# A change to a kernel

A Trainium2 kernel in Tile for eight cores. Each change is traced through the code before it is run; then its result is given, and at the end why.

## The inputs

From the reference program:

~~~python
kernel_name = 'mk_sandwich_d1_jaxref_r4_a225a8'
_drawn_inputs = setup_float32
def setup_float32(seed: int=0):
    np.random.seed(seed)
    _w = jnp.asarray
    def _L0_attn_setup():
        import jax, jax.numpy as jnp
        import numpy as np
        import math
        B, N, D, H = (8, 1024, 256, 16)
        DH = D // H
        key = jax.random.key(0)
        k1, k2, k3, k4 = jax.random.split(key, 4)
        s = 1.0 / math.sqrt(D)
        return {'x': jax.random.normal(k1, (B, N, D), dtype=jnp.float32), 'Wqk': jax.random.normal(k2, (D, D), dtype=jnp.float32) * s, 'Wv': jax.random.normal(k3, (D, D), dtype=jnp.float32) * s, 'Wo': jax.random.normal(k4, (D, D), dtype=jnp.float32) * s, 'tau': jnp.ones((H, 1, 1), dtype=jnp.float32)}
    _L0_attn_in = _L0_attn_setup()
    def _L0_ffn_setup():
        import jax, jax.numpy as jnp
        import numpy as np
        import math
        D_MODEL = 256
        D_FF = 1024
        NUM_EXPERTS = 8
        NUM_SHARED = 1
        E_ROUTED = NUM_EXPERTS - NUM_SHARED
        TOP_K = 2
        CAP_FACTOR = 1.25
        B, S = (4, 512)
        T = B * S
        CAPACITY = math.ceil(CAP_FACTOR * T * TOP_K / E_ROUTED)
        SHARED_SCALE = 1.0
        def _layernorm(x, g, b, eps=1e-05):
            mu = jnp.mean(x, axis=-1, keepdims=True)
            var = jnp.mean((x - mu) ** 2, axis=-1, keepdims=True)
            return (x - mu) * jax.lax.rsqrt(var + eps) * g + b
        key = jax.random.key(0)
        ks = jax.random.split(key, 10)
        s = 0.02
        return {'x': jax.random.normal(ks[0], (B, S, D_MODEL), dtype=jnp.float32), 'ln_g': jnp.ones((D_MODEL,), jnp.float32), 'ln_b': jnp.zeros((D_MODEL,), jnp.float32), 'Wr': jax.random.normal(ks[1], (D_MODEL, E_ROUTED), jnp.float32) * s, 'W1': jax.random.normal(ks[2], (E_ROUTED, D_MODEL, D_FF), jnp.float32) * s, 'W3': jax.random.normal(ks[3], (E_ROUTED, D_MODEL, D_FF), jnp.float32) * s, 'W2': jax.random.normal(ks[4], (E_ROUTED, D_FF, D_MODEL), jnp.float32) * s, 'W1s': jax.random.normal(ks[5], (D_MODEL, D_FF), jnp.float32) * s, 'W3s': jax.random.normal(ks[6], (D_MODEL, D_FF), jnp.float32) * s, 'W2s': jax.random.normal(ks[7], (D_FF, D_MODEL), jnp.float32) * s}
    _L0_ffn_in = _L0_ffn_setup()
    _d = {'L0_attn_x': _L0_attn_in['x'], 'L0_attn_Wqk': _L0_attn_in['Wqk'], 'L0_attn_Wv': _L0_attn_in['Wv'], 'L0_attn_Wo': _L0_attn_in['Wo'], 'L0_attn_tau': _L0_attn_in['tau'], 'L0_ffn_ln_g': _L0_ffn_in['ln_g'], 'L0_ffn_ln_b': _L0_ffn_in['ln_b'], 'L0_ffn_Wr': _L0_ffn_in['Wr'], 'L0_ffn_W1': _L0_ffn_in['W1'], 'L0_ffn_W3': _L0_ffn_in['W3'], 'L0_ffn_W2': _L0_ffn_in['W2'], 'L0_ffn_W1s': _L0_ffn_in['W1s'], 'L0_ffn_W3s': _L0_ffn_in['W3s'], 'L0_ffn_W2s': _L0_ffn_in['W2s']}
    _x0 = _d['L0_attn_x']
    _d['L0_attn_x'] = jax.random.normal(jax.random.fold_in(jax.random.key(0), 1), (4, 2048, 256), dtype=_x0.dtype)
    del _x0
    return _d
def setup_float32(seed=0):
    import zlib
    import numpy as np
    out = dict(_drawn_inputs(seed))
    spreads = {'L0_attn_tau': (1.0, 0.2), 'L0_ffn_ln_g': (1.0, 0.2), 'L0_ffn_ln_b': (0.0, 0.1)}
    factors = {}
    for name, (base, spread) in spreads.items():
        noise = np.random.default_rng([zlib.crc32(name.encode()), seed]).standard_normal(out[name].shape)
        drawn = base * np.exp(spread * noise) if base else spread * noise
        out[name] = jnp.asarray(drawn.astype(out[name].dtype))
    for name, factor in factors.items():
        out[name] = (out[name] * factor).astype(out[name].dtype)
    return out
def setup_inputs():
    return {k: jnp.asarray(v).astype(jnp.bfloat16) for k, v in setup_float32(0).items()}
~~~

## The kernel

This version passes the check below.

~~~python
import math
import numpy as np
import ml_dtypes
from concourse import mybir, bass
from concourse.libnrt import PhysicalAddress, get_dma_mask_from_physical, logical_to_physical_core_id
from concourse.kernels.custom_comms.operand import DstId, remote_transfer
BF = mybir.dt.bfloat16
F32 = mybir.dt.float32
ALU = mybir.AluOpType
ACT = mybir.ActivationFunctionType
AX = mybir.AxisListType
ENG = mybir.EngineType
NT = 8
E = 7
CAP = 732
EPS = 1e-5
ROW = 264
BIG = 16384
NONE = 8192
SLOTS = 128
PRE = 4
C2 = NT * E
def input_shard_spec():
    return {}
def _consts():
    bf = ml_dtypes.bfloat16
    I = np.eye(128, dtype=np.float32)
    J = np.ones((128, 128), np.float32)
    p = np.arange(128)
    tri = np.triu(J, 1)
    W = np.zeros((8, 128, 8, 128), np.float32)
    for pid in range(8):
        for r in range(8):
            W[pid, :, r] = tri - J + (I if r < pid else 0.0)
    cb = np.concatenate([I, -J / 256, I - J / 256, -J / 256, tri, J, p[:, None] // 16 == p[None, :] // 16, -BIG * I, tri - J + 1025 * I, -8 * J], axis=1).astype(bf)
    same = 0.5 * (p[:, None] // 16 == p[None, :] // 16).astype(np.float32)
    mask8 = (p[:, None] // 16 == np.arange(8)[None, :]).astype(np.float32)
    d16 = (p[:, None] % 16 == np.arange(16)[None, :]).astype(np.float32)
    rank = np.broadcast_to(np.arange(E, 0, -1, dtype=np.float32), (128, E))
    eps = np.broadcast_to(np.array([EPS, EPS * EPS, -0.5, -0.5], np.float32), (128, 4))
    cf = np.concatenate([same, mask8, d16, rank, eps, p[:, None] + 1.0], axis=1).astype(np.float32)
    return W.astype(bf).reshape(8, 128, 1024), cb, cf
def kernel(tc, ins, outs):
    nc = tc.nc
    V, G, A_, PE = nc.vector, nc.gpsimd, nc.scalar, nc.tensor
    x = ins["L0_attn_x"]
    out = outs[0]
    Wd, cbd, cfd = _consts()
    Wd = nc.inline_tensor(Wd, name="prefix_w")
    cbd = nc.inline_tensor(cbd, name="const_bf")
    cfd = nc.inline_tensor(cfd, name="const_f")
    A_.preload_act_table_set("natural_log_exp_and_others")
    pid = nc.sync.partition_id()
    xv = x.rearrange("b n d -> (b n) d").rearrange("(j p r) d -> p j (r d)", p=128, r=8)
    outv = out.rearrange("b n d -> (b n) d").rearrange("(j p r) d -> j p r d", p=128, r=8)
    def after(inst, prev):
        if prev is not None:
            tc.add_manual_dep(inst.ins, prev.ins.name, mybir.DependencyInfo(mybir.DependencyClass.Sync, mybir.DependencyReason.DATA), reason="order")
    with tc.sbuf_pool(name="const", bufs=1) as cp, tc.sbuf_pool(name="rot", bufs=2) as rot, tc.psum_pool(name="ps", bufs=7) as pp, tc.psum_pool(name="pw", bufs=1) as pw:
        def T(shape, dt, name):
            return cp.tile(shape, dt, name=name)
        def PS(shape, dt=F32):
            n = 1
            for s in shape[1:]:
                n *= s
            t = pp.tile([128, 512 if dt == F32 else 1024], dt, name="ps" if dt == F32 else "psb", tag="ps", uniquify=True)
            v = t[:, 0:n]
            if len(shape) == 3:
                v = v.rearrange("p (a b) -> p a b", a=shape[1])
            elif len(shape) == 4:
                v = v.rearrange("p (a b c) -> p a b c", a=shape[1], b=shape[2])
            return v
        wp_cm = tc.sbuf_pool(name="wexp", bufs=4)
        wp = wp_cm.__enter__()
        fr_cm = tc.sbuf_pool(name="front", bufs=1)
        fr = fr_cm.__enter__()
        def F(shape, dt, name):
            return fr.tile(shape, dt, name=name)
        xt = T([128, NT, 256], BF, "xt")
        for g in range(4):
            nc.sync.dma_start(out=xt[:, 2 * g:2 * g + 2, :], in_=xv[:, 2 * g:2 * g + 2, bass.ds(pid * 256, 256)])
        cb = T([128, 1280], BF, "cb")
        A_.dma_start(out=cb[:], in_=cbd.ap())
        ident, _, _, _, _, ones, same16, nbig, low, n8 = (cb[:, i * 128:(i + 1) * 128] for i in range(10))
        cen = [cb[:, 256:512], cb[:, 128:384]]
        def wload(eng, ap, k, name, pool=None):
            t = (pool or cp).tile([128, k, ap.shape[-1]], BF, name=name)
            return t, eng.dma_start(out=t[:], in_=ap.rearrange("(k p) f -> p k f", p=128))
        wqk, _ = wload(A_, ins["L0_attn_Wqk"], 2, "wqk", fr)
        cf = T([128, 164], F32, "cf")
        A_.dma_start(out=cf[:], in_=cfd.ap())
        same = cf[:, 0:128]
        nh2 = cf[:, 161:163]
        slot1 = cf[:, 163:164]
        mask8 = cf[:, 128:136]
        d16 = cf[:, 136:152]
        tier = cf[:, 152:159]
        eps1 = cf[:, 159:160]
        eps2 = cf[:, 160:161]
        wv, _ = wload(A_, ins["L0_attn_Wv"], 2, "wv", fr)
        wo, _ = wload(A_, ins["L0_attn_Wo"], 2, "wo", fr)
        wr, _ = wload(A_, ins["L0_ffn_Wr"], 2, "wr")
        taub = T([128, 2], BF, "taub")
        tau = ins["L0_attn_tau"]
        for blk in range(2):
            G.dma_start(out=taub[:, blk:blk + 1], in_=bass.AP(tau, 8 * blk, [[1, 8], [0, 16], [1, 1]]))
        gbb = T([128, 2, 2], BF, "gbb")
        G.dma_start(out=gbb[:, 0, :], in_=ins["L0_ffn_ln_g"].rearrange("(k p) -> p k", p=128))
        G.dma_start(out=gbb[:, 1, :], in_=ins["L0_ffn_ln_b"].rearrange("(k p) -> p k", p=128))
        bB = T([128, 2, 128], BF, "bB")
        G.tensor_copy(bB[:], gbb[:, 1, :, None].to_broadcast([128, 2, 128]))
        wpre = T([128, 1024], BF, "wpre")
        nc.sync.dma_start(out=wpre[:], in_=Wd.ap()[bass.ds(pid, 1)].rearrange("o p f -> (o p) f"))
        hhx = T([128, NT, ROW], BF, "hhx")
        hh = hhx[:, :, 0:256]
        w1s, _ = wload(nc.sync, ins["L0_ffn_W1s"], 2, "w1s")
        w3s, ld = wload(nc.sync, ins["L0_ffn_W3s"], 2, "w3s")
        w2s, ld2 = wload(nc.sync, ins["L0_ffn_W2s"], 8, "w2s")
        x1 = T([128, NT, 256], F32, "x1")
        hT = T([128, 2, 1024], BF, "hT")
        oh = T([128, E, 2, NT], BF, "oh")
        lg = T([128, NT, E], F32, "lg")
        allh = T([128, 8, 2 * C2], BF, "allh")
        D = F([128, 8, 16], F32, "D")
        allD = F([128, 8, 128], F32, "allD")
        tauf = T([128, 2], F32, "tauf")
        G.tensor_scalar(tauf[:], taub[:], 2.0 / math.sqrt(2048.0), None, ALU.mult)
        mtau = T([128, 2, 8], F32, "mtau")
        G.tensor_tensor(mtau[:], mask8[:, None, :].to_broadcast([128, 2, 8]), tauf[:, :, None].to_broadcast([128, 2, 8]), ALU.mult)
        gbf = T([128, 2, 2], F32, "gbf")
        xT = F([128, 2, 1024], BF, "xT")
        qk = F([128, NT, 256], BF, "qk")
        vT = F([128, 2, 1024], BF, "vT")
        st = T([128, NT, 6], F32, "st")
        mv = T([128, NT, 2], F32, "mv")
        rs = T([128, NT], F32, "rs")
        epv = T([128, NT], F32, "epv")
        def stats(g):
            for j in (2 * g, 2 * g + 1):
                V.bn_stats(st[:, j, :], xt[:, j, :])
                V.bn_aggr(mv[:, j, :], st[:, j, :])
        def rstd(h):
            s = slice(4 * h, 4 * h + 4)
            A_.activation(rs[:, s], mv[:, s, 1], ACT.Ln, bias=eps1)
            A_.activation(rs[:, s], rs[:, s], ACT.Exp, scale=-0.5)
        def xpose(g):
            tp = PS([128, 2, 2, 128], BF)
            for j in range(2):
                for k in range(2):
                    PE.transpose(tp[:, k, j, :], xt[:, 2 * g + j, k * 128:(k + 1) * 128], ident)
            A_.copy(xT[:, :, g * 256:(g + 1) * 256].rearrange("p k (j t) -> p k j t", j=2), tp)
        def centre(w, name, eng):
            wc = F([128, 2, 256], BF, name)
            ps = PS([128, 2, 256])
            for m in range(2):
                for k in range(2):
                    PE.matmul(ps[:, m, :], cen[k][:, m * 128:(m + 1) * 128], w[:, k, :], start=(k == 0), stop=(k == 1))
            eng(wc[:], ps)
            return wc
        def qproj(g):
            for j in (2 * g, 2 * g + 1):
                q = PS([128, 256])
                for k in range(2):
                    PE.matmul(q, xT[:, k, j * 128:(j + 1) * 128], wqc[:, k, :], start=(k == 0), stop=(k == 1))
                if j in (1, 3):
                    V.tensor_scalar(qk[:, j, :], q, rs[:, j:j + 1], None, ALU.mult)
                else:
                    A_.activation(qk[:, j, :], q, ACT.Copy, scale=rs[:, j:j + 1])
        prs = {}
        def gram(g):
            dt = PS([128, 2, 128])
            for blk in range(2):
                for t in range(2):
                    c = qk[:, 2 * g + t, blk * 128:(blk + 1) * 128]
                    PE.matmul(dt[:, blk, :], c, c, start=(t == 0), stop=(t == 1))
            prs[g] = rot.tile([128, 2, 8, 16], F32, name="prod")
            V.tensor_tensor(prs[g][:], dt.rearrange("p b (h e) -> p b h e", h=8),
                            mtau[:, :, :, None].to_broadcast([128, 2, 8, 16]), ALU.mult)
        def gred(g):
            V.tensor_reduce(D[:, 2 * g:2 * g + 2, :], prs[g][:].rearrange("p b h e -> p b e h"), AX.X, ALU.add)
        def warm(n):
            for _ in range(n):
                PE.matmul(wps[:], wz[:, 0:128], wz[:], start=True, stop=True)
        def xc(j):
            V.tensor_scalar(x1[:, j, :], xt[:, j, :], mv[:, j, 0:1], None, ALU.subtract)
        ms = tc.manual_schedule(engines={ENG.PE, ENG.Activation, ENG.DVE, ENG.Pool})
        ms.__enter__()
        wz = T([128, 512], BF, "wz")
        wps = pw.tile([128, 512], F32, name="wps")
        V.memset(wz[:], 0.0)
        warm(6)
        xr = T([128, E, ROW], BF, "xr")
        shw = T([128, NT, 256], BF, "shw")
        msk = T([128, E, 2 * NT], F32, "msk")
        msk2 = T([128, E, NT], F32, "msk2")
        for m in (msk, msk2):
            G.memset(m[:], 1.0)
            G.memset(m[:, :, 0:1], 0.0)
        G.memset(hhx[:, :, 256 + E:ROW], 0.0)
        G.memset(shw[:], 0.0)
        G.memset(xr[:], 0.0)
        tki = T([128, 1024], mybir.dt.int32, "tki")
        G.iota(tki[:], pattern=[[1, 1024]], base=-NONE, channel_multiplier=0)
        tok = T([128, 1024], F32, "tok")
        G.tensor_copy(tok[:], tki[:])
        slot = T([128, 1024], BF, "slot")
        G.tensor_copy(slot[:], slot1.to_broadcast([128, 1024]))
        wqc = centre(wqk, "wqc", A_.copy)
        for g in range(4):
            stats(g)
        xpose(0)
        xpose(1)
        rstd(0)
        xpose(2)
        qproj(0)
        xpose(3)
        rstd(1)
        qproj(1)
        gram(0)
        qproj(2)
        gram(1)
        gred(0)
        qproj(3)
        gram(2)
        gred(1)
        gram(3)
        gred(2)
        gred(3)
        G.tensor_scalar(gbf[:, 0], gbb[:, 0], (1.0 + EPS) ** -0.5, None, ALU.mult)
        G.tensor_copy(gbf[:, 1], gbb[:, 1])
        gwr = T([128, 2, E], F32, "gwr")
        for k in range(2):
            G.tensor_scalar(gwr[:, k, :], wr[:, k, :], gbf[:, 0, k:k + 1], None, ALU.mult)
        def split(src, name, n, psum=True):
            t = F([128, 2, 2, n], BF, name)
            if psum:
                f = F([128, 2, n], F32, name + "_f")
                A_.copy(f[:], src)
                src = f[:]
            G.tensor_copy(t[:, 0], src)
            G.tensor_tensor(t[:, 1], src, t[:, 0], ALU.subtract)
            return t
        gws = split(gwr[:], "gws", E, False)
        G.tensor_scalar(epv[:], mv[:, :, 1], EPS, EPS * EPS, ALU.mult, ALU.add)
        vxe = T([128, NT], F32, "vxe")
        G.tensor_scalar(vxe[:], mv[:, :, 1], EPS * EPS / (1.0 + EPS), None, ALU.add)
        with tc.collective(replica_groups=[list(range(8))], shared_outs=[allD[:]], sems=1) as cc:
            (recv,) = cc.sems
            cc.remote_dma_broadcast_einops(allD[:], D[:].rearrange("p a e -> p (a e)"), remote_sem=recv, repeat="R p f -> S p R f")
            for j in range(NT):
                xc(j)
            wvc = centre(wv, "wvc", A_.copy)
            woT = F([128, 2, 256], BF, "woT")
            tp = PS([128, 2, 256], BF)
            for dk in range(2):
                for ck in range(2):
                    PE.transpose(tp[:, dk, ck * 128:(ck + 1) * 128], wo[:, ck, dk * 128:(dk + 1) * 128], ident)
            A_.copy(woT[:], tp)
            ps = PS([128, 2, E])
            for m in range(2):
                for i in range(4):
                    PE.matmul(ps[:, m, :], cen[i % 2][:, m * 128:(m + 1) * 128], gws[:, i // 2, i % 2, :], start=(i == 0), stop=(i == 3))
            wrc = split(ps, "wrc", E)
            for n in range(2):
                for m in range(2):
                    vp = PS([128, 512])
                    for k in range(2):
                        PE.matmul(vp, wvc[:, k, m * 128:(m + 1) * 128], xT[:, k, n * 512:(n + 1) * 512], start=(k == 0), stop=(k == 1))
                    A_.copy(vT[:, m, n * 512:(n + 1) * 512], vp)
            ps = PS([128, 2, E])
            for ck in range(2):
                for i in range(4):
                    PE.matmul(ps[:, ck, :], woT[:, i % 2, ck * 128:(ck + 1) * 128], wrc[:, i // 2, i % 2, :], start=(i == 0), stop=(i == 3))
            Z = split(ps, "Z", E)
            woc = F([128, 2, 256], BF, "woc")
            ps = PS([128, 2, 256])
            for ck in range(2):
                for k in range(2):
                    PE.matmul(ps[:, ck, :], woT[:, k, ck * 128:(ck + 1) * 128], cen[k], start=(k == 0), stop=(k == 1))
            A_.copy(woc[:], ps)
            ps = PS([128, 2, 256])
            for ck in range(2):
                for k in range(2):
                    PE.matmul(ps[:, ck, :], wv[:, k, ck * 128:(ck + 1) * 128], cen[k], start=(k == 0), stop=(k == 1))
            cc.wait_inc(recv, 16, acquire=[allD[:]])
        dot = F([128, 8, 16], F32, "dot")
        red = V.tensor_reduce(dot[:].rearrange("p a e -> p (a e)"), allD[:].rearrange("p r f -> p f r"), AX.X, ALU.add)
        wvs = split(ps, "wvs", 256)
        w1, w3, w2 = [], [], []
        hist = [red, red]
        def wexp(e):
            for lst, nm, k in ((w1, "W1", 2), (w3, "W3", 2), (w2, "W2", 8)):
                t = wp.tile([128, k, 2048 // k], BF, name=nm.lower())
                d = nc.sync.dma_start(out=t[:], in_=ins["L0_ffn_" + nm][e].rearrange("(k p) f -> p k f", p=128))
                after(d, hist[-2])
                hist.append(d)
                lst.append(t)
        for e in range(4):
            wexp(e)
        dg = F([128, 8, 16], F32, "dg")
        V.tensor_tensor(dg[:], dot[:], d16[:, None, :].to_broadcast([128, 8, 16]), ALU.mult)
        q2e = PS([128, 128])
        PE.matmul(q2e, same, dg[:].rearrange("p a e -> p (a e)"), start=True, stop=True)
        xw = PS([128, NT, E])
        for j in range(NT):
            for i in range(4):
                PE.matmul(xw[:, j, :], xT[:, i % 2, j * 128:(j + 1) * 128], wrc[:, i // 2, i % 2, :], start=(i == 0), stop=(i == 3))
        lgx = T([128, NT, E], F32, "lgx")
        A_.copy(lgx[:], xw)
        bw = PS([128, E])
        for k in range(2):
            PE.matmul(bw, bB[:, k, :], wr[:, k, :], start=(k == 0), stop=(k == 1))
        bwr = T([128, E], F32, "bwr")
        A_.copy(bwr[:], bw)
        warm(4)
        l1 = F([128, 8, 16], F32, "l1")
        V.tensor_tensor(l1[:].rearrange("p a e -> p (a e)"), dot[:].rearrange("p a e -> p (a e)"), q2e, ALU.subtract)
        mx = T([128, 8], F32, "mx")
        V.tensor_reduce(mx[:], l1[:], AX.X, ALU.max)
        V.tensor_tensor(l1[:], l1[:], mx[:, :, None].to_broadcast([128, 8, 16]), ALU.subtract)
        A_.activation(l1[:], l1[:], ACT.Exp)
        A_.preload_act_table_set("silu_and_others")
        sm = T([128, 8], F32, "sm")
        V.tensor_reduce(sm[:], l1[:], AX.X, ALU.add)
        V.reciprocal(sm[:], sm[:])
        le = F([128, 8, 16], BF, "le")
        V.tensor_tensor(le[:], l1[:], sm[:, :, None].to_broadcast([128, 8, 16]), ALU.mult)
        A = F([128, 8, 8, 16], BF, "A")
        Al = F([128, 8, 8, 16], BF, "Al")
        T1 = F([128, 4, 2, 256], BF, "T1")
        ln = F([128, 8, 16], F32, "ln")
        G.tensor_tensor(ln[:], l1[:], sm[:, :, None].to_broadcast([128, 8, 16]), ALU.mult)
        G.tensor_tensor(ln[:], ln[:], le[:], ALU.subtract)
        for g in range(4):
            G.tensor_tensor(Al[:, 2 * g:2 * g + 2], ln[:, 2 * g:2 * g + 2, None, :].to_broadcast([128, 2, 8, 16]),
                            mask8[:, None, :, None].to_broadcast([128, 2, 8, 16]), ALU.mult)
        for g in range(4):
            V.tensor_tensor(A[:, 2 * g:2 * g + 2], le[:, 2 * g:2 * g + 2, None, :].to_broadcast([128, 2, 8, 16]),
                            same16.rearrange("p (h e) -> p h e", h=8)[:, None].to_broadcast([128, 2, 8, 16]), ALU.mult)
        def mix(g):
            t1 = PS([128, 2, 256])
            for blk in range(2):
                PE.matmul(t1[:, blk, :], A[:, 2 * g + blk].rearrange("p h e -> p (h e)"), woc[:, blk, :], start=True, stop=True)
            A_.copy(T1[:, g], t1)
        ssq = T([128, NT], F32, "ssq")
        cov = T([128, NT], F32, "cov")
        rsy = T([128, NT], F32, "rsy")
        vh = T([128, NT], F32, "vh")
        rsh = T([128, NT], F32, "rsh")
        gT = T([128, 8, 1024], BF, "gT")
        def h_a(g):
            ys = []
            for t in range(2):
                j = 2 * g + t
                y = PS([128, 256])
                for k in range(2):
                    PE.matmul(y, vT[:, k, j * 128:(j + 1) * 128], T1[:, g, k, :], start=(k == 0), stop=(k == 1))
                ys.append(y)
            def sq(t):
                j = 2 * g + t
                jk = rot.tile([128, 256], BF, name="jk")
                A_.activation(jk[:], ys[t], ACT.Square, scale=1.0 / 16.0, accum_out=ssq[:, j:j + 1])
            def cv(t):
                j = 2 * g + t
                jv = rot.tile([128, 256], BF, name="jv")
                V.scalar_tensor_tensor(jv[:], ys[t], 2.0 / 256.0, xt[:, j, :], ALU.mult, ALU.mult, accum_out=cov[:, j:j + 1])
            sq(0)
            cv(1)
            sq(1)
            cv(0)
            s = slice(2 * g, 2 * g + 2)
            V.tensor_tensor(rsy[:, s], ssq[:, s], epv[:, s], ALU.add)
            G.tensor_tensor(rsy[:, s], rsy[:, s], nh2, ALU.pow)
            return ys
        def h_b(g, y):
            js = (2 * g, 2 * g + 1)
            for j in js:
                V.scalar_tensor_tensor(vh[:, j:j + 1], rsy[:, j:j + 1], ssq[:, j:j + 1], cov[:, j:j + 1], ALU.mult, ALU.add)
            V.scalar_tensor_tensor(x1[:, js[0], :], y[0], rsy[:, js[0]:js[0] + 1], x1[:, js[0], :], ALU.mult, ALU.add)
            for j in js:
                V.scalar_tensor_tensor(vh[:, j:j + 1], vh[:, j:j + 1], rsy[:, j:j + 1], vxe[:, j:j + 1], ALU.mult, ALU.add)
            G.tensor_tensor(rsh[:, 2 * g:2 * g + 2], vh[:, 2 * g:2 * g + 2], nh2, ALU.pow)
            V.scalar_tensor_tensor(x1[:, js[1], :], y[1], rsy[:, js[1]:js[1] + 1], x1[:, js[1], :], ALU.mult, ALU.add)
        def h_h(g):
            for t in range(2):
                j = 2 * g + t
                if t:
                    V.tensor_scalar(hh[:, j, :], x1[:, j, :], rsh[:, j:j + 1], None, ALU.mult)
                else:
                    A_.activation(hh[:, j, :], x1[:, j, :], ACT.Copy, scale=rsh[:, j:j + 1])
        def h_c(g):
            tp = PS([128, 2, 256], BF)
            for k in range(2):
                for t in range(2):
                    PE.transpose(tp[:, k, t * 128:(t + 1) * 128], hh[:, 2 * g + t, k * 128:(k + 1) * 128], ident)
            s = slice(g * 256, (g + 1) * 256)
            for k in range(2):
                A_.activation(hT[:, k, s], tp[:, k, :], ACT.Identity, bias=gbf[:, 1, k:k + 1], scale=gbf[:, 0, k:k + 1])
        pend = {}
        def mm(n, m):
            a = PS([128, 512])
            b = PS([128, 512])
            for w, d in ((w1s, a), (w3s, b)):
                for k in range(2):
                    PE.matmul(d, w[:, k, m * 128:(m + 1) * 128], hT[:, k, n * 512:(n + 1) * 512], start=(k == 0), stop=(k == 1))
            pend[n, m] = [a, b]
        def silu(n, m):
            sa = rot.tile([128, 512], BF, name="sa", bufs=3)
            A_.activation(sa[:], pend[n, m][0], ACT.Silu)
            pend[n, m][0] = sa
        def shv(n, m):
            sa, b = pend.pop((n, m))
            V.tensor_tensor(gT[:, m, n * 512:(n + 1) * 512], sa[:], b, ALU.mult)
        def sh(n, m):
            mm(n, m)
            silu(n, m)
        def shared(n, m):
            sh(n, m)
            shv(n, m)
        def router_t():
            ps = PS([128, 2, 4, E])
            for g in range(4):
                for blk in range(2):
                    for i, (a, z) in enumerate(((A, 0), (A, 1), (Al, 0))):
                        PE.matmul(ps[:, blk, g, :], a[:, 2 * g + blk].rearrange("p h e -> p (h e)"), Z[:, z, blk, :], start=(i == 0), stop=(i == 2))
            return ps.rearrange("p k b e -> p k (b e)")
        def router_u(TZ):
            ps = PS([128, 2, 4 * E])
            for m in range(2):
                for i, (k, a, z) in enumerate(((0, 0, 0), (1, 0, 0), (0, 0, 1), (1, 0, 1), (0, 1, 0), (1, 1, 0))):
                    PE.matmul(ps[:, m, :], wvs[:, a, k, m * 128:(m + 1) * 128], TZ[:, z, k, :], start=(i == 0), stop=(i == 5))
            return ps
        def router_x(U):
            xu = PS([128, NT, E])
            for j in range(NT):
                b = j // 2
                for i in range(4):
                    PE.matmul(xu[:, j, :], xT[:, i % 2, j * 128:(j + 1) * 128], U[:, i // 2, i % 2, b * E:(b + 1) * E], start=(i == 0), stop=(i == 3))
            return xu
        bc = lambda v: v[:, :, None].to_broadcast([128, NT, E])
        ys = {}
        mix(0)
        mix(1)
        warm(2)
        ys[0] = h_a(0)
        mix(2)
        warm(2)
        ys[1] = h_a(1)
        mix(3)
        warm(2)
        h_b(0, ys[0])
        ys[2] = h_a(2)
        TZ = split(router_t(), "TZ", 4 * E)
        h_h(0)
        h_b(1, ys[1])
        ys[3] = h_a(3)
        U = split(router_u(TZ), "U", 4 * E)
        h_c(0)
        warm(4)
        h_h(1)
        h_b(2, ys[2])
        h_c(1)
        warm(1)
        xu = router_x(U)
        h_h(2)
        h_b(3, ys[3])
        mm(0, 0)
        silu(0, 0)
        h_h(3)
        mm(0, 1)
        V.tensor_tensor(lg[:], xu, bc(rsy), ALU.mult)
        shv(0, 0)
        V.tensor_tensor(lg[:], lg[:], lgx[:], ALU.add)
        h_c(2)
        silu(0, 1)
        h_c(3)
        V.tensor_tensor(lg[:], lg[:], bc(rsh), ALU.mult)
        shv(0, 1)
        V.tensor_tensor(lg[:], lg[:], bwr[:, None, :].to_broadcast([128, NT, E]), ALU.add)
        fr_cm.__exit__(None, None, None)
        lt_cm = tc.sbuf_pool(name="late", bufs=1)
        lt = lt_cm.__enter__()
        m1 = T([128, NT], F32, "m1")
        m2 = T([128, NT], F32, "m2")
        tt = T([128, NT, E], F32, "tt")
        tb = T([128, NT], F32, "tb")
        l2 = T([128, NT, E], F32, "l2")
        pje = lambda v: v.rearrange("p e j -> p j e")
        def top(src, mx, o):
            yield V.tensor_reduce(mx[:], src[:], AX.X, ALU.max)
            yield V.tensor_tensor(tt[:], src[:], bc(mx), ALU.is_equal)
            yield V.tensor_tensor(tt[:], tt[:], tier[:, None, :].to_broadcast([128, NT, E]), ALU.mult)
            yield V.tensor_reduce(tb[:], tt[:], AX.X, ALU.max)
            yield V.tensor_tensor(pje(o), tt[:], bc(tb), ALU.is_equal)
        def choose():
            yield from top(lg, m1, oh[:, :, 0, :])
            yield V.scalar_tensor_tensor(l2[:], pje(oh[:, :, 0, :]), -1e30, lg[:], ALU.mult, ALU.add)
            yield from top(l2, m2, oh[:, :, 1, :])
        ch = choose()
        for m in range(2, 6):
            shared(0, m)
            next(ch)
            next(ch)
        sh(0, 6)
        for _ in ch:
            pass
        shv(0, 6)
        with tc.collective(replica_groups=[list(range(8))], shared_outs=[allh[:]], sems=1) as cc:
            (recv,) = cc.sems
            cc.remote_dma_broadcast_einops(allh[:], oh[:].rearrange("p e c j -> p (e c j)"), remote_sem=recv, repeat="R p f -> S p R f")
            cc.wait_inc(recv, 16, acquire=[allh[:]])
        g1 = T([128, NT], F32, "g1")
        g2 = T([128, NT], F32, "g2")
        ga = T([128, NT, E], F32, "ga")
        gb = T([128, NT, E], F32, "gb")
        gate = hhx[:, :, 256:256 + E]
        G.tensor_tensor(g1[:], m1[:], m2[:], ALU.subtract)
        A_.activation(g1[:], g1[:], ACT.Tanh, scale=0.5)
        G.tensor_scalar(g2[:], g1[:], -0.5, 0.5, ALU.mult, ALU.add)
        G.tensor_scalar(g1[:], g1[:], 0.5, 0.5, ALU.mult, ALU.add)
        G.tensor_tensor(ga[:], pje(oh[:, :, 0, :]), bc(g1), ALU.mult)
        G.tensor_tensor(gb[:], pje(oh[:, :, 1, :]), bc(g2), ALU.mult)
        G.tensor_tensor(gate, ga[:], gb[:], ALU.add)
        hrow = nc.dram_tensor("hrow", [1024, ROW], BF).ap()
        G.dma_start(out=hrow.rearrange("(j p) c -> p j c", p=128), in_=hhx[:])
        shared(0, 7)
        shared(1, 0)
        sh(1, 1)
        P = PS([128, 2 * C2])
        tot = PS([128, 2 * C2])
        PE.matmul(P, nbig, oh[:].rearrange("p e c j -> p (e c j)"), start=True, stop=False)
        for r in range(8):
            PE.matmul(tot, ones, allh[:, r, :], start=(r == 0), stop=(r == 7))
        for r in range(8):
            PE.matmul(P, wpre[:, r * 128:(r + 1) * 128], allh[:, r, :], start=False, stop=(r == 7))
        inc = T([128, 2 * C2], F32, "inc")
        V.tensor_tensor_scan(inc[:], msk[:].rearrange("p e j -> p (e j)"), tot, 0.0, ALU.mult, ALU.subtract)
        K = T([128, E, 2, NT], BF, "K")
        V.scalar_tensor_tensor(K[:].rearrange("p e c j -> p (e c j)"), P, float(BIG - CAP), inc[:], ALU.add, ALU.is_lt)
        shv(1, 1)
        sh(1, 2)
        P2 = PS([128, E, NT])
        t2 = PS([128, E, NT])
        PE.matmul(P2, n8, ones[:, 0:C2].rearrange("p (e j) -> p e j", e=E), start=True, stop=False)
        for c in range(2):
            PE.matmul(t2, ones, K[:, :, c, :], start=(c == 0), stop=(c == 1))
        for c in range(2):
            PE.matmul(P2, low, K[:, :, c, :], start=False, stop=(c == 1))
        inc2 = T([128, E, NT], F32, "inc2")
        V.tensor_tensor_scan(inc2[:].rearrange("p e j -> p (e j)"), msk2[:].rearrange("p e j -> p (e j)"), t2.rearrange("p e j -> p (e j)"), 0.0, ALU.mult, ALU.add)
        scb = T([128, E, NT], BF, "scb")
        V.tensor_tensor(scb[:], P2, inc2[:], ALU.add)
        most = T([128, 1], mybir.dt.int32, "most")
        V.tensor_reduce(most[:], inc2[:, :, NT - 1], AX.X, ALU.max)
        shv(1, 2)
        sh(1, 3)
        xe = lt.tile([128, 2, E, 128], BF, name="xe")
        ye = lt.tile([128, E, 256], BF, name="ye")
        ST = lt.tile([128, E, 1024], BF, name="ST")
        rcv = lt.tile([128, NT, 8, 256], BF, name="rcv")
        idf = T([128, E, 2], F32, "idf")
        idx = T([128, E], mybir.dt.uint32, "idx")
        gs = T([128, E], F32, "gs")
        scw = {}
        scd = nc.dram_tensor("scd", [E, 1024], BF).ap()
        def spread():
            ps = PS([128, 128], BF)
            PE.transpose(ps[0:C2, :], scb[:].rearrange("p e j -> p (e j)"), ident)
            sct = T([C2, 128], BF, "sct")
            A_.copy(sct[:], ps[0:C2, :])
            nc.sync.dma_start(out=scd.rearrange("e (j p) -> (e j) p", p=128), in_=sct[:])
        def bload(e):
            scw[e] = rot.tile([128, 1024], BF, name="scw", bufs=4)
            nc.sync.dma_start(out=scw[e][:], in_=scd[e:e + 1, :].to_broadcast([128, 1024]))
        def find(e):
            jk = rot.tile([128, 1024], BF, name="jx", bufs=1)
            V.scalar_tensor_tensor(jk[:], scw[e][:], slot1, tok[:], ALU.is_equal, ALU.mult, accum_out=idf[:, e, 0:1])
            G.tensor_scalar(idx[:, e:e + 1], idf[:, e, 0:1], float(NONE), None, ALU.add)
            G.indirect_dma_start(out=xr[:, e, :], out_offset=None, in_=hrow, in_offset=bass.IndirectOffsetOnAxis(ap=idx[:, e:e + 1], axis=0),
                                 bounds_check=1023, oob_is_err=False)
        def bcast(e):
            scw[e] = rot.tile([128, 1024], BF, name="scw", bufs=4)
            for h in range(2):
                ps = PS([128, 512])
                c = slice(h * 512, h * 512 + 512)
                for j in range(4):
                    PE.matmul(ps[:, j * 128:(j + 1) * 128], scb[:, e, 4 * h + j:4 * h + j + 1].to_broadcast([128, 128]), ident, start=True, stop=True)
                jk = rot.tile([128, 1024], BF, name="jx", bufs=1)[:, c]
                V.scalar_tensor_tensor(jk, ps, slot1, tok[:, c], ALU.is_equal, ALU.mult, accum_out=idf[:, e, h:h + 1])
                A_.copy(scw[e][:, c], ps)
            G.tensor_scalar(idx[:, e:e + 1], idf[:, e, 0:1], idf[:, e, 1:2], float(NONE), ALU.add, ALU.add)
            G.indirect_dma_start(out=xr[:, e, :], out_offset=None, in_=hrow, in_offset=bass.IndirectOffsetOnAxis(ap=idx[:, e:e + 1], axis=0),
                                 bounds_check=1023, oob_is_err=False)
        def select(e):
            V.tensor_scalar(ST[:, e], scw[e][:], slot1, None, ALU.is_equal)
        def rows(e):
            tp = PS([128, 2, 128], BF)
            for k in range(2):
                PE.transpose(tp[:, k, :], xr[:, e, k * 128:(k + 1) * 128], ident)
            for k in range(2):
                A_.activation(xe[:, k, e, :], tp[:, k, :], ACT.Identity, bias=gbf[:, 1, k:k + 1], scale=gbf[:, 0, k:k + 1])
            G.tensor_copy(gs[:, e:e + 1], xr[:, e, 256 + e:257 + e])
        def shared_out(j, o, stop):
            for m in range(8):
                PE.matmul(o, gT[:, m, j * 128:(j + 1) * 128], w2s[:, m, :], start=(m == 0), stop=stop and m == 7)
        def pre(j):
            o = PS([128, 256])
            shared_out(j, o, True)
            A_.copy(shw[:, j, :], o)
        def up(e, h, ge):
            a = PS([128, 512])
            b = PS([128, 512])
            for w, d in ((w1, a), (w3, b)):
                for m in range(4):
                    for k in range(2):
                        PE.matmul(d[:, m * 128:(m + 1) * 128], w[e][:, k, (h * 4 + m) * 128:(h * 4 + m + 1) * 128], xe[:, k, e, :], start=(k == 0), stop=(k == 1))
            sa = rot.tile([128, 512], BF, name="sa", bufs=3)
            A_.activation(sa[:], a, ACT.Silu)
            V.tensor_tensor(ge[:, h * 4:h * 4 + 4, :].rearrange("p m s -> p (m s)"), sa[:], b, ALU.mult)
        def down(e, ge):
            yp = PS([128, 256])
            for m in range(8):
                PE.matmul(yp, ge[:, m, :], w2[e][:, m, :], start=(m == 0), stop=(m == 7))
            return A_.activation(ye[:, e, :], yp, ACT.Copy, scale=gs[:, e:e + 1])
        spread()
        bcast(0)
        shv(1, 3)
        for e in range(1, 4):
            bload(e)
        for m in range(4, 8):
            shared(1, m)
        select(0)
        bload(4)
        for e in (1, 2, 3):
            find(e)
            select(e)
            if e < 3:
                bload(e + 4)
        for j in range(PRE):
            if j == PRE - 1:
                rows(0)
            pre(2 * j + 1)
        over = nc.values_load(most[0:1, 0:1], min_val=0, max_val=1024) > SLOTS
        ges = {}
        for e in range(E):
            ges[e] = rot.tile([128, 8, 128], BF, name="ge")
            up(e, 0, ges[e])
            if e:
                last = down(e - 1, ges[e - 1])
            if e + 1 < E:
                rows(e + 1)
            up(e, 1, ges[e])
            if e == E - 1:
                A_.preload_act_table_set("natural_log_exp_and_others")
            if e + 4 < E:
                find(e + 4)
                select(e + 4)
            if 0 < e and e + 3 < E:
                wexp(e + 3)
        with tc.If(over):
            flat = rcv[:].rearrange("p j r d -> p (j r d)")
            A_.preload_act_table_set("silu_and_others")
            go = T([128, E, NT], F32, "go")
            goe = T([128, 1, NT], F32, "goe")
            V.tensor_scalar(go[:], scb[:], float(SLOTS), None, ALU.is_gt)
            V.tensor_tensor(go[:], go[:], gate.rearrange("p j e -> p e j"), ALU.mult)
            fw = [flat[:, i * 2048:(i + 1) * 2048].rearrange("p (k f) -> p k f", k=k) for i, k in ((0, 2), (1, 2), (2, 8))]
            fg = flat[:, 6144:14336].rearrange("p (m t) -> p m t", m=8)
            with tc.For_i(0, E, 1) as e:
                for t, nm, k in zip(fw, ("W1", "W3", "W2"), (2, 2, 8)):
                    nc.sync.dma_start(out=t, in_=ins["L0_ffn_" + nm][bass.ds(e, 1)].rearrange("o (k p) f -> p (o k) f", p=128))
                V.tensor_copy(goe[:], go[:, bass.ds(e, 1), :])
                for n in range(2):
                    for m in range(8):
                        ab = [PS([128, 512]), PS([128, 512])]
                        for w, d in zip(fw, ab):
                            for k in range(2):
                                PE.matmul(d, w[:, k, m * 128:(m + 1) * 128], hT[:, k, n * 512:(n + 1) * 512], start=(k == 0), stop=(k == 1))
                        sa = rot.tile([128, 512], BF, name="sa", bufs=3)
                        A_.activation(sa[:], ab[0], ACT.Silu)
                        V.tensor_tensor(fg[:, m, n * 512:(n + 1) * 512], sa[:], ab[1], ALU.mult)
                for j in range(NT):
                    o = PS([128, 256])
                    for m in range(8):
                        PE.matmul(o, fg[:, m, j * 128:(j + 1) * 128], fw[2][:, m, :], start=(m == 0), stop=(m == 7))
                    V.scalar_tensor_tensor(shw[:, j, :], o, goe[:, 0, j:j + 1], shw[:, j, :], ALU.mult, ALU.add)
            A_.preload_act_table_set("natural_log_exp_and_others")
        last = down(E - 1, ges[E - 1])
        recvb = [rcv[:, j] for j in range(NT)]
        sto = T([128, NT, 6], F32, "sto")
        mvo = T([128, NT, 2], F32, "mvo")
        rso = T([128, NT], F32, "rso")
        nmo = T([128, NT], F32, "nmo")
        def comb_a(j):
            c = slice(j, j + 1)
            o = PS([128, 256])
            if j % 2 == 0:
                shared_out(j, o, False)
            PE.matmul(o, ident, shw[:, j, :], start=(j % 2 == 1), stop=False)
            for e in range(E):
                PE.matmul(o, ST[:, e, j * 128:(j + 1) * 128], ye[:, e, :], start=False, stop=(e == E - 1))
            V.bn_stats(sto[:, j, :], o)
            V.bn_aggr(mvo[:, j, :], sto[:, j, :])
            A_.activation(rso[:, c], mvo[:, j, 1:2], ACT.Ln, bias=eps1)
            A_.activation(rso[:, c], rso[:, c], ACT.Exp, scale=-0.5)
            return o
        def comb_b(j, o):
            c = slice(j, j + 1)
            V.tensor_scalar(nmo[:, c], mvo[:, j, 0:1], rso[:, c], mv[:, j, 0:1], ALU.mult, ALU.subtract)
            t = rot.tile([128, 256], F32, name="t")
            V.scalar_tensor_tensor(t[:], o, rso[:, c], x1[:, j, :], ALU.mult, ALU.add)
            V.tensor_scalar(rcv[:, j, 0, :], t[:], nmo[:, c], None, ALU.subtract)
        with tc.collective(replica_groups=[list(range(8))], shared_outs=[rcv[:]], sems=NT) as cc:
            order = [1, 3, 5, 7, 0, 2, 4, 6]
            def send(j):
                for arm in tc.SwitchCoreId([ENG.Pool], n=128):
                    rank = arm.logical % 8
                    ps = int(arm) % 128
                    pd = logical_to_physical_core_id(arm.logical - rank, arm.node_id_4, trn_type="TRN2")
                    engs = [q for q in range(16) if get_dma_mask_from_physical(ps, pd) >> q & 1][:8]
                    pa = PhysicalAddress.from_phys(pd)
                    if rank:
                        cc.remote_dma_fused([remote_transfer(dst_ids=[DstId(rid=pa.rid, pnc=pa.pnc)], dma_engine_mask=sum(1 << q for q in engs),
                                                             remote_sem=cc.sems[j].sem, src=rcv[:, j, 0, :], dst=recvb[j][:, rank, :])])
                    else:
                        if j == order[0]:
                            cc.wait_entry_barrier(synchronizes=[])
                        cc.wait_inc(cc.sems[j], 7 * len(engs), acquire=[recvb[j]])
                nc.sync.dma_start(out=outv[j], in_=recvb[j], cond=(pid < 1))
            held = None
            for j in order:
                o = comb_a(j)
                if held:
                    comb_b(*held)
                    send(held[0])
                held = j, o
                if j == order[-1]:
                    comb_b(*held)
                    send(j)
                    held = None
        ms.__exit__(None, None, None)
        lt_cm.__exit__(None, None, None)
        wp_cm.__exit__(None, None, None)
~~~

## The check

Each version is built for the chip and then run in the instruction-level simulator with its race detector on. The run must end, and the outputs must be finite and agree with the reference within bounds. A version can fail by a data race, a semaphore race, a deadlock, NaN or inf, wrong values, a read of memory that it has not written, or a refusal by the build. The simulator fills memory that was never written with NaN and refuses most reads of bytes that still belong to an earlier tile. Tile gives a tile its slot at its first write; tiles of one tag take their slots in the order in which the code first writes them, while other ready work may be reordered; a deadlock over slots is found when the kernel is built. The race detector takes semaphore waits and drains, with what follows from them, as order. Queue order serves between TensorE's matmuls and transposes, except in the row-tile case below; on another engine it does not order a compute instruction's write after an earlier compute instruction's read, whatever the distance. It also counts as data races, when nothing orders them, two engines on one PSUM bank and 32-partition quadrant, reads included; two matmuls from different row tiles of one tiling mode into one bank and quadrant; and two Pool instructions in which different Q7 cores both read or both write the same 16 partitions, the cores being counted from each operand's start partition. A wait on an engine's compute instruction covers its earlier compute instructions. Most reads of SBUF or PSUM bytes last written under another tensor's name are refused, padding included.

## Change 1, to the kernel above

~~~diff
--- before.py
+++ after.py
@@ -525,7 +525,8 @@
         G.dma_start(out=hrow.rearrange("(j p) c -> p j c", p=128), in_=hhx[:])
         shared(0, 7)
         shared(1, 0)
-        sh(1, 1)
+        shared(1, 1)
+        sh(1, 2)
         P = PS([128, 2 * C2])
         tot = PS([128, 2 * C2])
         PE.matmul(P, nbig, oh[:].rearrange("p e c j -> p (e c j)"), start=True, stop=False)
@@ -537,8 +538,8 @@
         V.tensor_tensor_scan(inc[:], msk[:].rearrange("p e j -> p (e j)"), tot, 0.0, ALU.mult, ALU.subtract)
         K = T([128, E, 2, NT], BF, "K")
         V.scalar_tensor_tensor(K[:].rearrange("p e c j -> p (e c j)"), P, float(BIG - CAP), inc[:], ALU.add, ALU.is_lt)
-        shv(1, 1)
-        sh(1, 2)
+        shv(1, 2)
+        sh(1, 3)
         P2 = PS([128, E, NT])
         t2 = PS([128, E, NT])
         PE.matmul(P2, n8, ones[:, 0:C2].rearrange("p (e j) -> p e j", e=E), start=True, stop=False)
@@ -550,10 +551,8 @@
         V.tensor_tensor_scan(inc2[:].rearrange("p e j -> p (e j)"), msk2[:].rearrange("p e j -> p (e j)"), t2.rearrange("p e j -> p (e j)"), 0.0, ALU.mult, ALU.add)
         scb = T([128, E, NT], BF, "scb")
         V.tensor_tensor(scb[:], P2, inc2[:], ALU.add)
-        most = T([128, 1], mybir.dt.int32, "most")
-        V.tensor_reduce(most[:], inc2[:, :, NT - 1], AX.X, ALU.max)
-        shv(1, 2)
-        sh(1, 3)
+        shv(1, 3)
+        sh(1, 4)
         xe = lt.tile([128, 2, E, 128], BF, name="xe")
         ye = lt.tile([128, E, 256], BF, name="ye")
         ST = lt.tile([128, E, 1024], BF, name="ST")
@@ -624,10 +623,12 @@
             return A_.activation(ye[:, e, :], yp, ACT.Copy, scale=gs[:, e:e + 1])
         spread()
         bcast(0)
-        shv(1, 3)
+        most = T([128, 1], mybir.dt.int32, "most")
+        V.tensor_reduce(most[:], inc2[:, :, NT - 1], AX.X, ALU.max)
+        shv(1, 4)
         for e in range(1, 4):
             bload(e)
-        for m in range(4, 8):
+        for m in range(5, 8):
             shared(1, m)
         select(0)
         bload(4)
@@ -637,7 +638,7 @@
             if e < 3:
                 bload(e + 4)
         for j in range(PRE):
-            if j == PRE - 1:
+            if j == PRE - 2:
                 rows(0)
             pre(2 * j + 1)
         over = nc.values_load(most[0:1, 0:1], min_val=0, max_val=1024) > SLOTS
@@ -645,10 +646,10 @@
         for e in range(E):
             ges[e] = rot.tile([128, 8, 128], BF, name="ge")
             up(e, 0, ges[e])
+            if e + 1 < E:
+                rows(e + 1)
             if e:
                 last = down(e - 1, ges[e - 1])
-            if e + 1 < E:
-                rows(e + 1)
             up(e, 1, ges[e])
             if e == E - 1:
                 A_.preload_act_table_set("natural_log_exp_and_others")
@@ -657,6 +658,14 @@
                 select(e + 4)
             if 0 < e and e + 3 < E:
                 wexp(e + 3)
+        order = [1, 3, 5, 7, 0, 2, 4, 6]
+        def routed(j, o, es, first, last):
+            for e in es:
+                PE.matmul(o, ST[:, e, j * 128:(j + 1) * 128], ye[:, e, :], start=first and e == es[0], stop=last and e == es[-1])
+        acc = {}
+        for j in order[:2]:
+            acc[j] = PS([128, 256])
+            routed(j, acc[j], range(E - 1), True, False)
         with tc.If(over):
             flat = rcv[:].rearrange("p j r d -> p (j r d)")
             A_.preload_act_table_set("silu_and_others")
@@ -666,13 +675,14 @@
             V.tensor_tensor(go[:], go[:], gate.rearrange("p j e -> p e j"), ALU.mult)
             fw = [flat[:, i * 2048:(i + 1) * 2048].rearrange("p (k f) -> p k f", k=k) for i, k in ((0, 2), (1, 2), (2, 8))]
             fg = flat[:, 6144:14336].rearrange("p (m t) -> p m t", m=8)
+            fps = [PS([128, 512]) for _ in range(4)]
             with tc.For_i(0, E, 1) as e:
                 for t, nm, k in zip(fw, ("W1", "W3", "W2"), (2, 2, 8)):
                     nc.sync.dma_start(out=t, in_=ins["L0_ffn_" + nm][bass.ds(e, 1)].rearrange("o (k p) f -> p (o k) f", p=128))
                 V.tensor_copy(goe[:], go[:, bass.ds(e, 1), :])
                 for n in range(2):
                     for m in range(8):
-                        ab = [PS([128, 512]), PS([128, 512])]
+                        ab = fps[2 * (m % 2):2 * (m % 2) + 2]
                         for w, d in zip(fw, ab):
                             for k in range(2):
                                 PE.matmul(d, w[:, k, m * 128:(m + 1) * 128], hT[:, k, n * 512:(n + 1) * 512], start=(k == 0), stop=(k == 1))
@@ -680,7 +690,7 @@
                         A_.activation(sa[:], ab[0], ACT.Silu)
                         V.tensor_tensor(fg[:, m, n * 512:(n + 1) * 512], sa[:], ab[1], ALU.mult)
                 for j in range(NT):
-                    o = PS([128, 256])
+                    o = fps[j % 4][:, 0:256]
                     for m in range(8):
                         PE.matmul(o, fg[:, m, j * 128:(j + 1) * 128], fw[2][:, m, :], start=(m == 0), stop=(m == 7))
                     V.scalar_tensor_tensor(shw[:, j, :], o, goe[:, 0, j:j + 1], shw[:, j, :], ALU.mult, ALU.add)
@@ -693,12 +703,16 @@
         nmo = T([128, NT], F32, "nmo")
         def comb_a(j):
             c = slice(j, j + 1)
-            o = PS([128, 256])
-            if j % 2 == 0:
-                shared_out(j, o, False)
-            PE.matmul(o, ident, shw[:, j, :], start=(j % 2 == 1), stop=False)
-            for e in range(E):
-                PE.matmul(o, ST[:, e, j * 128:(j + 1) * 128], ye[:, e, :], start=False, stop=(e == E - 1))
+            if j in acc:
+                o = acc[j]
+                PE.matmul(o, ident, shw[:, j, :], start=False, stop=False)
+                routed(j, o, [E - 1], False, True)
+            else:
+                o = PS([128, 256])
+                if j % 2 == 0:
+                    shared_out(j, o, False)
+                PE.matmul(o, ident, shw[:, j, :], start=(j % 2 == 1), stop=False)
+                routed(j, o, range(E), False, True)
             V.bn_stats(sto[:, j, :], o)
             V.bn_aggr(mvo[:, j, :], sto[:, j, :])
             A_.activation(rso[:, c], mvo[:, j, 1:2], ACT.Ln, bias=eps1)
@@ -711,7 +725,6 @@
             V.scalar_tensor_tensor(t[:], o, rso[:, c], x1[:, j, :], ALU.mult, ALU.add)
             V.tensor_scalar(rcv[:, j, 0, :], t[:], nmo[:, c], None, ALU.subtract)
         with tc.collective(replica_groups=[list(range(8))], shared_outs=[rcv[:]], sems=NT) as cc:
-            order = [1, 3, 5, 7, 0, 2, 4, 6]
             def send(j):
                 for arm in tc.SwitchCoreId([ENG.Pool], n=128):
                     rank = arm.logical % 8
~~~

### Trace

1. The hunks in order.
 - Hunks 1 to 3: `shared(1, 1)` completes at once, and the half-finished shared column held across routing moves up by one. Tag `ps`, `sa`, `gT[:, m, 512:1024]`. `most` is no longer computed here.
 - Hunk 4: `most` is computed after `bcast(0)`, `shv(1, 4)` follows, and the loop starts at 5.
 - Hunk 5: `rows(0)` runs at j=2 instead of 3.
 - Hunk 6: `rows(e + 1)` comes before `down(e - 1)`.
 - Hunk 7: `order`, `routed`, and two accumulators `acc[1]`, `acc[3]` of tag `ps`, opened before the If.
 - Hunks 8 and 9: four tiles `fps` replace the tiles made in the loop.
 - Hunks 10 and 11: `comb_a` finishes `acc`; the old `order` line goes.

2. Is every column of `gT` for n=1 still produced once? (1,0) and (1,1) come from `shared`. (1,2) is `sh` before P and `shv` after K. (1,3) is `sh` before P2 and `shv` after scb. (1,4) is `sh` before the late tiles and `shv` after `bcast(0)`. (1,5) to (1,7) come from `range(5, 8)`. Every `pend.pop((n, m))` finds its key, so eight columns are written before `pre(1)` reads `gT`.

3. Can these hunks run out of the seven `ps` slots? At P: b(1,2) waits, a(1,2) is freed by its Silu, and P and tot take two, so four at most. V's order is the scan, K, then `shv(1, 2)`; the scan and K need only P and tot, whose matmuls sit behind (1,2) on PE. Next come a, b of (1,3), with P2 and t2: again four. At `spread` and `bcast(0)`: b(1,4), one transpose tile and two 512-wide tiles, again four. In `bcast`, V's read and `A_.copy(scw[e][:, c], ps)` wait for no later PE instruction, and `shv(1, 4)` follows on V without PE ever waiting for it to issue the bcast matmuls. No cycle is formed. `sa` has three buffers and in code order at most one is held here.

4. `most` now reads `inc2[:, :, NT - 1]` later. `inc2` is a bufs=1 const tile, written by the scan and not rewritten. Its reader is `nc.values_load(most[0:1, 0:1]...)`, still after the reduce in code order, with the loop of `pre` between. Written before read, under its own name.

5. `rows(0)` at j=2 reads `xr[:, 0, :]`. Its writers are the memset and the gather in `bcast(0)`, both earlier in code. Pool's copy to `gs[:, 0:1]` queues behind the gathers of `find(1)` to `find(3)`, which need V and the sync queue's loads of `scd`. Those depend on `spread`, already past PE. Nothing there waits for `pre(5)`.

6. The expert loop, by hand.
 - e=0: up(0,0), rows(1), up(0,1), find(4), select(4). The gather for 1 was queued by `find(1)`.
 - e=3: up(3,0), rows(4), down(2), up(3,1), wexp(6). The gather for 4 came at e=0.
 - e=6: up(6,0), no rows, down(5), up(6,1).

 Does the moved `rows` overwrite anything `down` needs? It writes `xe[:, k, e + 1, :]` and `gs[:, e + 1]`; down(e-1) reads `gs[:, e - 1]`. The columns are disjoint.

7. The slots of the loop: `ge` has two. ges[2] is first written in up(2,0); ges[0] was last read by down(0) at e=1. So up(e,0) never waits for a down placed after it. `wexp(4)` at e=1 reuses expert 0's weights, whose last reader down(0) is earlier in the same trip. For `ps`: two for up(e,0), one for rows, one for down, two for up(e,1), each with a reader on ACT or V that is queued without needing a later PE instruction.

8. `acc`: `routed(1, acc[1], range(E - 1), True, False)` gives e=0 start=True, e=1 to 5 start=False, no stop; then the same for j=3. Are all operands ready? `ye[:, 0..5]` are written by down(0) to down(5), the last at e=6, before this code. `ST[:, e]`: select(0) to select(3), then 4, 5, 6 at e=0, 1, 2. `ye[:, 6]` is not read here.

9. Does the open sum survive until `comb_a`? Each accumulator has its own bank of tag `ps`, and the Trainium skill's PSUM page confines a first_mm clear to the bank and quadrants of its output. acc[3] opens in another bank than acc[1]. The branch uses four more tiles, and down(6) a seventh at worst: 2 + 4 + 1 = 7, which equals the pool even if the branch's four were still held. Both `acc` tiles have later readers, so their slots are not handed on. `wps` is in its own pool.

10. `comb_a(1)`: the identity matmul on `shw[:, 1, :]`, start=False, adds where bits are set by e=0; then `routed(j, o, [E - 1], False, True)` adds expert 6 and stops. The terms are 0 to 5, shw, and 6: all seven experts and the shared part. For j=1 and 3, shw was filled by `pre(1)` and `pre(3)`, so no `shared_out` is due. The branch's additions to shw precede this read in code, and `shw` itself is not folded in before the If. For j=5, 7 the else arm starts with shw; for 0, 2, 4, 6 `shared_out` starts. Parity agrees.

11. Later slots: j=5 takes a fresh `ps` after comb_b(1) is in code, since `comb_a(5)` follows the second trip, whose `comb_b(*held)` frees acc[1]. If slot order were cyclic and the bank of acc[1] were due, its last reader on V is already queued ahead. The DVE work of comb_a(3) waits only for PE matmuls issued before j=5.

12. In the branch, `fps` is first written inside `For_i`. Trip m=0 uses fps[0], fps[1]; m=1 uses 2, 3; m=2 returns to 0, 1, with start=True on k=0, after the Silu and multiply of m=0, which are dependences through the same tiles. m=7 uses 2, 3. The second half uses `fps[j % 4][:, 0:256]`: j=0 to 3, then again 0 to 3 after V's accumulation into shw. Four tiles remain live through a trip and none else is asked for, so no slot pressure arises with two `acc` held. `goe` already has its tile made outside and its first write within the loop. Across trips, the loop's back edge is a full barrier by default. Each bank is filled before being read.

13. Names: `order` is defined before `send` uses it; `first` and `last` are parameters inside `routed`, and the outer `last` is unaffected. `es[0]` and `es[-1]` work on a range. Collective semaphores are untouched, and `cc.sems[j]` still pairs with j.

14. Weighing: no fault was followed to an end. The riskiest new access is the accumulation that stays open in `acc` over the conditional block; it is opened by `start=first and e == es[0]` in a private bank and closed by `routed(j, o, [E - 1], False, True)`. Some doubt remains over how tiles first written in the loop and tiles held over the If are placed, since the builder's code is not printed. The forecast is that the version passes.

Verdict before the run: it passes the check (chance of passing: 86 in 100).

### Result

The version passed the check.

## Why change 1 passed

A near version deadlocked:

~~~text
concourse.bass_interp.DeadlockException: Deadlock detected!
Tile ps_1572 (needed by I-1550, BassTileConditionalBlock from kernel.py::669) is waiting for a slot of tag 'ps' (without tag= or offset=, a tile's tag is its name) of pool 'ps' (bufs=7); only 2 of that tag's slots are held (by ps_1536, ps_1543), but this control-flow block can't start until as many are free as its body uses.
If the tiles on a line above must be live at the same time, raise bufs= for their tag or give some of them another tag.
Core 0, ins I-1798, InstMatmult from kernel.py::622 deadlocked waiting for instruction I-1787, InstMatmult from kernel.py::694 to start in instruction I-1798
[cut]
~~~

From that version to this one:

~~~diff
--- before.py
+++ after.py
@@ -676,4 +676,5 @@
             fw = [flat[:, i * 2048:(i + 1) * 2048].rearrange("p (k f) -> p k f", k=k) for i, k in ((0, 2), (1, 2), (2, 8))]
             fg = flat[:, 6144:14336].rearrange("p (m t) -> p m t", m=8)
+            fps = [PS([128, 512]) for _ in range(4)]
             with tc.For_i(0, E, 1) as e:
                 for t, nm, k in zip(fw, ("W1", "W3", "W2"), (2, 2, 8)):
@@ -682,5 +683,5 @@
                 for n in range(2):
                     for m in range(8):
-                        ab = [PS([128, 512]), PS([128, 512])]
+                        ab = fps[2 * (m % 2):2 * (m % 2) + 2]
                         for w, d in zip(fw, ab):
                             for k in range(2):
@@ -690,5 +691,5 @@
                         V.tensor_tensor(fg[:, m, n * 512:(n + 1) * 512], sa[:], ab[1], ALU.mult)
                 for j in range(NT):
-                    o = PS([128, 256])
+                    o = fps[j % 4][:, 0:256]
                     for m in range(8):
                         PE.matmul(o, fg[:, m, j * 128:(j + 1) * 128], fw[2][:, m, :], start=(m == 0), stop=(m == 7))
~~~

The change could most easily have broken at the slots of tag `ps` on entry to `with tc.If(over):`. `acc[1]` and `acc[3]` are opened before the block and are read only after it, in `comb_a` and `comb_b`, so they hold two of seven slots throughout and cannot be freed while it waits.

The rule comes from the near version's message: a control-flow block "can't start until as many are free as its body uses". In that version the body made new tiles, `ab = [PS([128, 512]), PS([128, 512])]` and `o = PS([128, 256])`. With two held, five were free and still not enough, so the body wanted at least six (exact number not printed). The message names the block as the waiter. It also names a matmul at the line of `down` that waits for a matmul at the line of the block's `PE.matmul(o, fg...`.

Here `fps = [PS([128, 512]) for _ in range(4)]` supplies all the body's PSUM tiles, through `fps[2 * (m % 2):2 * (m % 2) + 2]` and `fps[j % 4][:, 0:256]`. Four are needed and five are free, so the block can start. In the earlier passing kernel no `ps` tile was held across the block, which left all seven free.

The sum is right because `routed` ends in `comb_a` with `[E - 1]`, start False.

On a chip. No chip run of this version is shown, and a pass in the simulator leaves that open.

The trace in hindsight. Steps 9 and 12 decided it: two `acc` tiles, four `fps` tiles and one for `down(E - 1, ...)` make 7, within `bufs=7`. Recounted, that holds, and on entry four are needed against five free. The rule that a block waits for its whole body's slots before starting is stated in no step; the trace reached a sufficient count without it, and step 14 ranked the open sum above the slots. The pass settles step 14's doubt about how tiles held over the block and tiles first written in it are placed. Hunk and loop counts agree with the code. Step 3's counts of four are too low as bounds: `PE.matmul(P2, n8, ...)` does not need `K`, so `P`, `tot`, b(1,2), a and b of (1,3) and `P2` can be held together, which is already six. Its conclusion stands, because the readers of `P` and `tot` wait for no PE instruction later than the matmuls into these two, and the matmuls into `t2` need `K`, so `P` and `tot` have been read before `t2` is written.

To carry over. When a tile that the body does not use is made to live across a Tile `If` or loop, add the tiles so held to the number its body uses of the same tag, and compare the sum with `bufs`; with a sum within `bufs` the block can start, and above it, it may never.
